# A change to a kernel

A Trainium2 kernel in raw Bass. Each change is traced through the code before it is run; then its result is given, and at the end why.

## The inputs

From the reference program:

~~~python
kernel_name = 'mk_gnn_preln_d1_gnn_r64_f679d0'
~~~

The reference program's inputs, by name, type and shape:

~~~text
x: float32 [100000, 128]
src: int32 [50000]
dst: int32 [50000]
edge_attr_16: float32 [50000, 16]
edge_type_2: int32 [50000]
L0_gnn_W1: float32 [146, 128]
L0_gnn_b1: float32 [128]
L0_gnn_W2: float32 [128, 128]
L0_gnn_b2: float32 [128]
L0_gnn_Ws: float32 [128, 128]
L0_gnn_bs: float32 [128]
L0_gnn_gamma: float32 [128]
L0_gnn_beta: float32 [128]
~~~

## The kernel

This version passes the check below. Parts that the changes do not touch are left out, as marked.

~~~python
from contextlib import ExitStack
import numpy as np
import concourse.bass as bass
from concourse import mybir
P = 128
D = 128
N = 100000
E = 50000
EF = 16
TYPES = 2
G = 4
BLK = G * P
EB = -(-E // BLK)
ET = EB * G
EP = EB * BLK
NB = -(-N // BLK)
NP = NB * BLK
PAIR = 2 * P
PAIRS = NP // PAIR
ROW = D + 4
DST = D
QL = 32
QH = -(-PAIRS // QL)
PAIR_BITS, QL_BITS = 8, 5
# ... lines 25 to 30 stand in the diff
C_BASE = C_SLOT + PAIR
# ... lines 32 to 40 stand in the diff
        self.turn, self.slot = turn, slot
    @property
    def n(self):
        return self.turn * U + self.slot
    def back(self, k):
        return Step(self.turn + (self.slot - k) // U, (self.slot - k) % U)
    def use(self, ring):
        return self.turn * (U // ring) + self.slot // ring
    def exists(self, total):
        return not isinstance(self.turn, int) or 0 <= self.n < total
def run_blocks(eng, total, lag, step):
    turns = total // U
    for n in range(PEEL * U):
        step(Step(n // U, n % U))
    with eng.Fori(PEEL, turns) as turn:
        for slot in range(U):
# ... lines 57 to 67 stand in the diff
    ctx = ExitStack()
    with ctx:
        def sb(name, shape, dt=f32):
            return ctx.enter_context(nc.sbuf_tensor(name, shape, dt))
        def pb(name, shape, dt=f32):
            return ctx.enter_context(nc.psum_tensor(name, shape, dt))
        def sem(name):
            return ctx.enter_context(nc.semaphore(name))
        cst = sb("cst", [P, C_END])
        ident = cst[:, C_ID:C_ID + P]
        slot_of = cst[:, C_SLOT:C_SLOT + PAIR]
        tri = cst[:, C_TRI:C_TRI + P]
# ... lines 80 to 86 left out
        gamma_bc = sb("gamma_bc", [P, D])
        beta_bc = sb("beta_bc", [P, D])
        pick_rows = sb("pick_rows", [P, P], bf16)
        bs_parts = sb("bs_parts", [P, BLK], bf16)
        bs_hi = sb("bs_hi", [P, BLK], bf16)
        bs_rest = sb("bs_rest", [P, BLK])
        src_sb = sb("src_sb", [P, ET], i32)
        dst_sb = sb("dst_sb", [P, ET], i32)
        next_sb = sb("next_sb", [P, ET], i32)
        dst_f = sb("dst_f", [P, ET])
        next_f = sb("next_f", [P, ET])
        q_int = sb("q_int", [P, 2, ET], i32)
# ... lines 99 to 104 stand in the diff
        upto = sb("upto", [QH, QL])
        total = sb("total", [QH, 2])
        offset = sb("offset", [QH, 2])
        is_sorted = sb("is_sorted", [QH, 2])
        tab_f = sb("tab_f", [QH, QL, 2])
        tab_i = sb("tab_i", [QH, QL, 2], i32)
        table = sb("table", [1, QH * QL * 2], i32)
# ... lines 112 to 121 stand in the diff
        xn = sb("xn", [P, 2, G, D])
        hT = sb("hT", [D, 2, BLK])
# ... lines 124 to 149 stand in the diff
        s_x = [sem(f"x_loaded{i}") for i in range(U)]
        s_win = [sem(f"windows_loaded{i}") for i in range(R)]
        s_winx = [sem(f"extra_windows_loaded{i}") for i in range(4)]
        s_out = [sem(f"out_stored{i}") for i in range(R)]
        s_set = sem("setup_chain")
        s_passed = sem("waits_passed")
# ... lines 156 to 162 stand in the diff
        e_idx = sem("edge_indices")
        e_stats = sem("edge_stats")
        e_mom = sem("edge_moments")
# ... lines 166 to 182 stand in the diff
        n_sel = sem("node_sel")
        n_xb = sem("node_x_beta")
        n_u = sem("node_u")
        n_r = sem("node_r")
        n_stats2 = sem("node_stats2")
# ... lines 188 to 194 stand in the diff
        def extra_slot(s, q):
            return 2 * (s.slot % 2) + q
        def wait_ahead(eng, semaphore, value):
            eng.wait_ge(semaphore, value)
            eng.sem_inc(s_passed, 1)
        def load_table(eng, s):
            row = table[0:1, bass.ds(s.n * 4, 4)]
            _, v = nc.values_load_multi_w_load_instructions(
                row, engines=[eng.engine], min_val=0, max_val=EP,
                skip_runtime_bounds_check_because="the table's entries are at most EP by its construction")
            return v
        block = ctx.enter_context(nc.Block())
        @block.sync
        def _(sp):
            sp.dma_start(src_sb[:, :], src).then_inc(s_idx, 16)
# ... lines 210 to 215 stand in the diff
            sp.dma_start(w2_sb[:, :], w2).then_inc(s_w, 16)
            sp.dma_start(b1_col[:, :], b1).then_inc(s_w, 16)
            sp.dma_start(b2_bc[:, :], b2.partition_broadcast(P)).then_inc(s_w, 16)
            sp.dma_start(ws_sb[:, :], ws).then_inc(s_w, 16)
# ... lines 220 to 233 stand in the diff
                    sp.dma_start(msg_store[bass.ds(m.n, 1), :, :, :].rearrange("a p g r -> (a p) g r"),
                                 msg[:, m.slot % R, :, :]).then_inc(s_mst[m.slot % R], 16)
            run_blocks(sp, EB, 3, edge_step)
# ... lines 237 to 242 stand in the diff
            sp.wait_ge(s_tab, 16)
            sp.wait_ge(s_pad, 16)
            for i in range(R):
                sp.wait_ge(s_mst[i], 16 * len(range(i, EB, R)))
# ... lines 247 to 249 left out
            def node_step(s):
                if s.exists(NB):
# ... lines 252 to 266 stand in the diff
                        es = extra_slot(e, q)
                        with sp.If(v[2 * q + 1] > 0):
                            with sp.Fori(0, v[2 * q + 1]) as c:
                                sp.wait_ge(x_used[es], sp.snap(doubles[es]) + 1)
                                first = nc.s_assert_within(
                                    v[2 * q] + P + c * (2 * P), 0, EP,
                                    skip_runtime_bounds_check_because="windows past the first start before EP")
                                sp.dma_start(win_x[:, es, :, :],
# ... lines 275 to 286 stand in the diff
        def _(pool):
            nc.gpsimd.memset(pad_rows[:, :, :], -1.0).then_inc(s_fill, 1)
            pool.wait_ge(s_idx, 16)
            def edge_step(s):
                free = s.back(U)
                if free.exists(EB):
                    pool.wait_ge(e_norm, free.n + 1)
                nc.gpsimd.tensor_copy(idx[:, s.slot, :], src_sb[:, bass.ds(s.n * G, G)]).then_inc(e_idx, 1)
                wait_ahead(pool, e_idx, s.n + 1)
                for g in range(G):
                    pool.indirect_dma_start(
                        out=xg[:, s.slot, g, :], out_offset=None, in_=x,
                        in_offset=bass.IndirectOffsetOnAxis(ap=idx[:, s.slot, g:g + 1], axis=0),
                    ).then_inc(s_gather[s.slot], 16)
# ... lines 301 to 338 stand in the diff
                    if h.back(2).exists(NB):
                        act.wait_ge(n_u, h.back(2).n + 1)
# ... lines 341 to 358 stand in the diff
            def link(ins):
                chain[0] += 1
                ins.then_inc(s_set, 1)
                dve.wait_ge(s_set, chain[0])
            nc.vector.memset(msg[:, :, :, :], 0.0)
            link(nc.vector.memset(ones[:, :], 1.0))
            dve.wait_ge(s_w, 160)
            dve.wait_ge(s_cst, 16)
            nc.vector.tensor_copy(pick_rows[:, :], cst[:, C_ROWS:C_ROWS + P])
            link(nc.vector.tensor_copy(bs_hi[:, :], bs_bc[:, :]))
            nc.vector.tensor_copy(bs_parts[0:32, :], bs_hi[0:32, :])
            link(nc.vector.tensor_tensor(bs_rest[:, :], bs_bc[:, :], bs_hi[:, :], ALU.subtract))
            link(nc.vector.tensor_copy(bs_hi[:, :], bs_rest[:, :]))
            nc.vector.tensor_copy(bs_parts[32:64, :], bs_hi[32:64, :])
# ... lines 373 to 378 stand in the diff
                                    ALU.bitwise_and)
            nc.vector.tensor_copy(dst_f[:, :], dst_sb[:, :])
            link(nc.vector.tensor_copy(next_f[:, :], next_sb[:, :]))
            nc.vector.tensor_copy(q_f[:, :, :], q_int[:, :, :])
            link(nc.vector.tensor_tensor(next_f[:, :], next_f[:, :], dst_f[:, :], ALU.is_lt))
            nc.vector.tensor_reduce(falls[:, 0:1], next_f[:, :], axis=AX.X, op=ALU.add)
            nc.vector.tensor_reduce(falls[:, 1:2], next_f[:, :], axis=AX.X, op=ALU.add)
            for hot, k, n in ((hot_h, 0, QH), (hot_l, 1, QL)):
                last = nc.vector.tensor_tensor(hot[:, :, :], q_f[:, k, :].unsqueeze(2).to_broadcast([P, ET, n]),
                                               cst[:, C_QL:C_QL + n].unsqueeze(1).to_broadcast([P, ET, n]), ALU.is_equal)
            last.then_inc(s_hot, 1)
            def edge_step(s):
                if s.exists(EB):
                    dve.wait_ge(s_gather[s.slot], (s.turn + 1) * (16 * G))
                    for g in range(G):
                        last = nc.vector.bn_stats(stats[:, s.slot % 2, g, :], xg[:, s.slot, g, :])
                    last.then_inc(e_stats, 1)
# ... lines 396 to 422 stand in the diff
                        dve.wait_ge(s_mst[m.slot % R], m.use(R) * 16)
                    nc.vector.tensor_copy(msg[:, m.slot % R, :, DST], dst_f[:, bass.ds(m.n * G, G)])
# ... lines 425 to 439 stand in the diff
            link(nc.vector.tensor_scalar(tab_f[:, :, 1], count[:, :], total[:, 0:1], float(P - 1), ALU.max, ALU.add))
            link(nc.vector.tensor_copy(tab_i[:, :, :], tab_f[:, :, :]))
            nc.vector.tensor_scalar(tab_i[:, :, 1], tab_i[:, :, 1], 8, None, ALU.arith_shift_right).then_inc(s_tabi, 1)
            dve.wait_ge(s_tab, 16)
# ... lines 444 to 493 stand in the diff
                            with dve.Fori(0, v[2 * q + 1]):
                                done = dve.snap(doubles[es])
# ... lines 496 to 547 stand in the diff
                    if s.back(2).exists(EB):
                        pe.wait_ge(e_h, s.back(2).n + 1)
# ... lines 550 to 559 stand in the diff
                    pe.wait_ge(e_h, z.n + 1)
                    nc.tensor.matmul(ps_z[z.slot % 2][:, :], w1_x[:, :], hT[:, z.slot % 2, :], start=False, stop=True)\
                      .then_inc(e_z, 1)
                m = s.back(2)
                if m.exists(EB):
                    pe.wait_ge(e_t, m.n + 1)
                    if m.back(2).exists(EB):
                        pe.wait_ge(e_msg, m.back(2).n + 1)
                    for g in range(G):
                        last = nc.tensor.matmul(ps_m[m.slot % 2][:, g * D:(g + 1) * D],
# ... lines 570 to 577 stand in the diff
            for reg in doubles:
                pe.reg_mov(reg, 0)
            for i in range(4):
                pe.sem_inc(x_used[i], 1)
            def node_step(s):
                if s.exists(NB):
                    pe.wait_ge(n_norm, s.n + 1)
                    if s.back(2).exists(NB):
                        pe.wait_ge(n_h, s.back(2).n + 1)
                    else:
                        pe.wait_ge(e_h, EB)
                    for g in range(G):
                        last = nc.tensor.transpose(ps_t[s.slot % 2][:, g * P:(g + 1) * P], xn[:, s.slot % 2, g, :], ident)
                    last.then_inc(n_tr, 1)
                u = s.back(1)
                if u.exists(NB):
                    v = load_table(pe, u)
                    ps_u = ps_m[u.slot % 2]
                    if u.back(2).exists(NB):
                        pe.wait_ge(n_r, u.back(2).n + 1)
                    else:
                        pe.wait_ge(e_msg, EB)
# ... lines 600 to 604 left out
                    for q in range(2):
                        es = extra_slot(u, q)
                        with pe.If(v[2 * q + 1] > 0):
                            with pe.Fori(0, v[2 * q + 1]) as c:
                                pe.wait_ge(x_sel[es], pe.snap(doubles[es]) + 1)
                                for w in range(2):
                                    for k in range(2):
                                        g = 2 * q + k
                                        last = nc.tensor.matmul(ps_u[:, g * D:(g + 1) * D],
                                                                sel_x[:, es, w, k * P:(k + 1) * P], win_x[:, es, w, 0:D],
                                                                start=False, stop=False)
                                last.then_inc(x_used[es], 1)
                                pe.reg_add(doubles[es], doubles[es], 1)
                    pe.wait_ge(n_sel, u.n + 1)
                    for q in range(2):
                        for k in range(2):
                            g = 2 * q + k
                            last = nc.tensor.matmul(ps_u[:, g * D:(g + 1) * D], sel[:, u.slot % 2, q, k * P:(k + 1) * P],
                                                    win[:, u.slot % R, q, 0:D], start=False, stop=(g == G - 1))
                    last.then_inc(n_u, 1)
            run_blocks(pe, NB, 1, node_step)
def kernel(x, src, dst, edge_attr_16, edge_type_2, L0_gnn_W1, L0_gnn_b1, L0_gnn_W2, L0_gnn_b2, L0_gnn_Ws, L0_gnn_bs,
# ... lines 627 to 629 left out
    def padded(a, rows, fill=0):
        a = np.asarray(a)
        whole = np.full((rows,) + a.shape[1:], fill, a.dtype)
# ... lines 633 to 639 stand in the diff
    consts[:, C_SLOT:C_SLOT + PAIR] = np.arange(PAIR).reshape(P, 2).T.reshape(1, PAIR)
    consts[:, C_BASE:C_BASE + PAIRS] = -np.arange(0, NP, PAIR)
# ... lines 642 to 652 stand in the diff
    arrays = {f"in_{k}": np.ascontiguousarray(a) for k, a in arrays.items()}
    nc = bacc.Bacc("TRN2", target_bir_lowering=False, num_devices=1)
    args = [nc.dram_tensor(k, a.shape, mybir.dt.from_np(a.dtype), kind="ExternalInput").ap() for k, a in arrays.items()]
    out = nc.dram_tensor("out", (NP, D), mybir.dt.float32, kind="ExternalOutput").ap()
    build(nc, *args, out)
    result = run_bass_kernel_spmd(nc, [arrays], core_ids=[0])
    return result.results[0]["out"][:N]
~~~

## The check

Each version is built for the chip and then run in the instruction-level simulator with its race detector on. The run must end, and the outputs must be finite and agree with the reference within bounds. A version can fail by a data race, a semaphore race, a deadlock, NaN or inf, wrong values, a read of memory that it has not written, or a refusal by the build. The simulator fills memory that was never written with NaN and refuses most reads of bytes that still belong to an earlier tile.

## Change 1, to the kernel above

~~~diff
--- before.py
+++ after.py
@@ -25,6 +25,7 @@
 EPS = 1e-5
 U = 8
 R = 4
+DVE_TILES = 3
 PEEL = 1
 C_ID = 0
 C_SLOT = C_ID + P
@@ -32,9 +33,12 @@
 C_QL = C_BASE + PAIRS
 C_TRI = C_QL + QL
 C_ROWS = C_TRI + P
-C_TYPE = C_ROWS + P
-C_EPS = C_TYPE + 1
-C_END = C_EPS + 1
+C_EPS = C_ROWS + P
+C_DIAG = C_EPS + 1
+C_FOLD = C_DIAG + G * QL
+C_END = C_FOLD + QH
+SEG = ET // G
+assert NB == 2 * EB and SEG <= P and G * QH <= P
 assert 1 << PAIR_BITS == PAIR and 1 << QL_BITS == QL and QH <= P
 class Step:
     def __init__(self, turn, slot):
@@ -57,11 +61,12 @@
             step(Step(turn, slot))
     for n in range(turns * U, total + lag):
         step(Step(n // U, n % U))
-def build(nc, x, src, dst, dst_next, type_rows, ef_rows, w1, b1, w2, b2, ws, bs, gamma, beta, consts, out):
+def build(nc, x, src, dst, dst_next, types, ef_rows, w1, b1, w2, b2, ws, bs, gamma, beta, consts, out):
     f32, bf16, i32 = mybir.dt.float32, mybir.dt.bfloat16, mybir.dt.int32
     ALU, ACT = mybir.AluOpType, mybir.ActivationFunctionType
     AX = mybir.AxisListType
     messages = nc.dram_tensor("messages", (EP + 2 * P, ROW), f32, kind="Internal").ap()
+    hot_types = nc.dram_tensor("hot_types", (TYPES, ET, P), f32, kind="Internal").ap()
     msg_store = messages[0:EP, :].rearrange("(p b g) r -> b p g r", p=P, g=G)
     x_rows = x.rearrange("(b q p k) d -> b p q (k d)", q=2, p=P, k=2)
     out_rows = out.rearrange("(b q p k) d -> b p q (k d)", q=2, p=P, k=2)
@@ -99,6 +104,10 @@
         q_f = sb("q_f", [P, 2, ET])
         hot_h = sb("hot_h", [P, ET, QH], bf16)
         hot_l = sb("hot_l", [P, ET, QL], bf16)
+        type_sb = sb("type_sb", [P, ET], i32)
+        type_hot = sb("type_hot", [P, TYPES, ET])
+        type_turned = sb("type_turned", [SEG, TYPES, G * P])
+        counts = sb("counts", [G * QH, G * QL])
         falls = sb("falls", [P, 2])
         ones = sb("ones", [P, P])
         count = sb("count", [QH, QL])
@@ -112,10 +121,15 @@
         pad_rows = sb("pad_rows", [P, 2, ROW])
         xg = sb("xg", [P, U, G, D])
         idx = sb("idx", [P, U, G], i32)
-        ty = sb("ty", [TYPES, R, BLK], i32)
         ez = sb("ez", [TYPES + EF, R, BLK])
         msg = sb("msg", [P, R, G, ROW])
         stats = sb("stats", [P, 2, G, 6])
+        shift = sb("shift", [P, 2, G])
+        x_stats = sb("x_stats", [P, 2, 2 * G, 6])
+        x_moments = sb("x_moments", [P, 2, 2 * G, 2])
+        x_mv = sb("x_mv", [P, NB * G, 2])
+        x_rstd = sb("x_rstd", [P, NB * G])
+        x_shift = sb("x_shift", [P, NB * G])
         moments = sb("moments", [P, R, G, 2])
         std = sb("std", [P, R, G])
         rstd = sb("rstd", [P, 2, G])
@@ -124,26 +138,31 @@
         tT = sb("tT", [D, 2, BLK])
         xb = sb("xb", [P, U, G, D])
         win = sb("win", [P, R, 2, ROW])
+        rel = sb("rel", [P, R, 2])
         sel = sb("sel", [P, 2, 2, PAIR])
         win_x = sb("win_x", [P, 4, 2, ROW])
         sel_x = sb("sel_x", [P, 4, 2, PAIR])
-        r = sb("r", [P, R, G, D])
+        r = sb("r", [P, U, G, D])
         stats2 = sb("stats2", [P, 2, G, 6])
         moments2 = sb("moments2", [P, R, G, 2])
         std2 = sb("std2", [P, R, G])
-        rstd2 = sb("rstd2", [P, 2, G])
+        rstd2 = sb("rstd2", [P, R, G])
+        shift2 = sb("shift2", [P, R, G])
         y = sb("y", [P, R, G, D])
         ps_t = [pb(f"ps_t{i}", [D, BLK]) for i in range(2)]
         ps_z = [pb(f"ps_z{i}", [D, BLK]) for i in range(2)]
         ps_m = [pb(f"ps_m{i}", [P, BLK]) for i in range(2)]
         ps_q = pb("ps_q", [QH, BLK])
+        ps_h = pb("ps_h", [G * QH, G * QL])
         s_idx = sem("src_loaded")
         s_lists = sem("dst_loaded")
         s_cst = sem("consts_loaded")
         s_w = sem("weights_loaded")
         s_gather = [sem(f"gathered{i}") for i in range(U)]
         s_ez = [sem(f"edge_feats_loaded{i}") for i in range(R)]
-        s_ty = [sem(f"types_loaded{i}") for i in range(R)]
+        s_types = sem("types_list_loaded")
+        s_turned = sem("types_turned_stored")
+        s_xa = [sem(f"x_loaded_for_stats{i}") for i in range(U)]
         s_mst = [sem(f"messages_stored{i}") for i in range(R)]
         s_pad = sem("pad_rows_stored")
         s_tab = sem("table_ready")
@@ -156,7 +175,13 @@
         s_fill = sem("fills_done")
         s_bias = sem("bias_parts_ready")
         s_hot = sem("one_hots_ready")
+        s_thot = sem("types_hot")
+        s_ttr = sem("types_transposed")
+        s_tcp = sem("types_turned")
         s_hist = sem("histogram_ready")
+        s_folded = sem("histogram_masked")
+        s_xstd = sem("x_std_ready")
+        s_xnorm = sem("x_rstd_and_shift_ready")
         s_tot = sem("totals_ready")
         s_off = sem("offsets_ready")
         s_tabi = sem("table_computed")
@@ -166,17 +191,16 @@
         e_std = sem("edge_std")
         e_rstd = sem("edge_rstd")
         e_norm = sem("edge_normed")
-        e_type = sem("edge_types_hot")
+        x_st = sem("x_block_stats")
+        x_mo = sem("x_block_moments")
+        x_kept = sem("x_block_moments_kept")
+        e_rinv = sem("edge_inverse_std")
         e_tr = sem("edge_transposed")
         e_h = sem("edge_hT")
         e_z = sem("edge_z")
         e_t = sem("edge_tT")
         e_m = sem("edge_m")
         e_msg = sem("edge_msg")
-        n_stats = sem("node_stats")
-        n_mom = sem("node_moments")
-        n_std = sem("node_std")
-        n_rstd = sem("node_rstd")
         n_norm = sem("node_normed")
         n_tr = sem("node_transposed")
         n_h = sem("node_hT")
@@ -188,7 +212,10 @@
         n_mom2 = sem("node_moments2")
         n_std2 = sem("node_std2")
         n_rstd2 = sem("node_rstd2")
-        n_cen = sem("node_centred")
+        n_fac2 = sem("node_rstd2_shift2")
+        n_ln = [sem(f"node_normalised{i}") for i in range(2)]
+        n_gam = sem("node_times_gamma")
+        n_rel = sem("node_rel")
         n_y = sem("node_y")
         x_sel = [sem(f"extra_sel{i}") for i in range(4)]
         x_used = [sem(f"extra_used{i}") for i in range(4)]
@@ -210,6 +237,7 @@
             sp.dma_start(dst_sb[:, :], dst).then_inc(s_lists, 16)
             sp.dma_start(next_sb[:, :], dst_next).then_inc(s_lists, 16)
             sp.dma_start(cst[:, :], consts).then_inc(s_cst, 16)
+            sp.dma_start(type_sb[:, :], types).then_inc(s_types, 16)
             sp.dma_start(w1_x[:, :], w1[0:D, :]).then_inc(s_w, 16)
             sp.dma_start(w1_e[0:TYPES, :], w1[D + EF:D + EF + TYPES, :]).then_inc(s_w, 16)
             sp.dma_start(w1_e[TYPES:TYPES + EF, :], w1[D:D + EF, :]).then_inc(s_w, 16)
@@ -220,14 +248,26 @@
             sp.dma_start(bs_bc[:, :], bs.partition_broadcast(P)).then_inc(s_w, 16)
             sp.dma_start(gamma_bc[:, :], gamma.partition_broadcast(P)).then_inc(s_w, 16)
             sp.dma_start(beta_bc[:, :], beta.partition_broadcast(P)).then_inc(s_w, 16)
+            sp.wait_ge(s_tcp, 1)
+            for k in range(TYPES):
+                sp.dma_start(hot_types[k].rearrange("(c t) p -> t c p", c=G),
+                             type_turned[:, k, :].rearrange("t (c p) -> t c p", c=G)).then_inc(s_turned, 16)
+            sp.wait_ge(s_turned, 16 * TYPES)
+            def load_x(ring, slot, n):
+                sp.dma_start(xb[:, slot, :, :].rearrange("p (q k) d -> p q (k d)", q=2),
+                             x_rows[bass.ds(n, 1), :, :, :].rearrange("a p q f -> (a p) q f")).then_inc(ring[slot], 16)
             def edge_step(s):
                 if s.exists(EB):
                     if s.back(R).exists(EB):
                         sp.wait_ge(e_z, s.back(R).n + 1)
-                    sp.dma_start(ty[:, s.slot % R, :], type_rows[bass.ds(s.n, 1), :, :].rearrange("a t e -> (a t) e"))\
-                      .then_inc(s_ty[s.slot % R], 16)
+                    sp.dma_start(ez[0:TYPES, s.slot % R, :].rearrange("k (t p) -> k t p", t=G),
+                                 hot_types[:, bass.ds(s.n * G, G), :]).then_inc(s_ez[s.slot % R], 16)
                     sp.dma_start(ez[TYPES:, s.slot % R, :], ef_rows[bass.ds(s.n, 1), :, :].rearrange("a t e -> (a t) e"))\
                       .then_inc(s_ez[s.slot % R], 16)
+                    if s.back(R).exists(EB):
+                        sp.wait_ge(x_mo, s.back(R).n + 1)
+                    for i in range(2):
+                        load_x(s_xa, (2 * s.slot + i) % U, s.n * 2 + i)
                 m = s.back(3)
                 if m.exists(EB):
                     sp.wait_ge(e_msg, m.n + 1)
@@ -237,6 +277,9 @@
             sp.wait_ge(s_fill, 1)
             sp.dma_start(messages[EP:EP + 2 * P, :].rearrange("(p k) r -> p k r", k=2), pad_rows[:, :, :])\
               .then_inc(s_pad, 16)
+            sp.wait_ge(x_mo, EB)
+            for n in range(U):
+                load_x(s_x, n, n)
             sp.wait_ge(s_tabi, 1)
             sp.dma_start(table[:, :].rearrange("o (a b) -> o a b", a=QH), tab_i[:, :, :].rearrange("a b c -> a (b c)"))\
               .then_inc(s_tab, 16)
@@ -252,15 +295,14 @@
                     free = s.back(U)
                     if free.exists(NB):
                         sp.wait_ge(n_y, free.n + 1)
-                    sp.dma_start(xb[:, s.slot, :, :].rearrange("p (q k) d -> p q (k d)", q=2),
-                                 x_rows[bass.ds(s.n, 1), :, :, :].rearrange("a p q f -> (a p) q f")).then_inc(s_x[s.slot], 16)
+                        load_x(s_x, s.slot, s.n)
                     v = load_table(sp, s)
                     if s.back(R).exists(NB):
                         sp.wait_ge(n_u, s.back(R).n + 1)
                     for q in range(2):
                         sp.dma_start(win[:, s.slot % R, q, :], messages[bass.ds(v[2 * q], P), :])\
                           .then_inc(s_win[s.slot % R], 16)
-                e = s.back(3)
+                e = s.back(2)
                 if e.exists(NB):
                     v = load_table(sp, e)
                     for q in range(2):
@@ -275,12 +317,12 @@
                                              messages[bass.ds(first, 2 * P), :]
                                              .rearrange("(k p) r -> p k r", k=2)).then_inc(s_winx[es], 16)
                                 sp.reg_add(doubles[es], doubles[es], 1)
-                o = s.back(6)
+                o = s.back(8)
                 if o.exists(NB):
                     sp.wait_ge(n_y, o.n + 1)
                     sp.dma_start(out_rows[bass.ds(o.n, 1), :, :, :].rearrange("a p q f -> (a p) q f"),
                                  y[:, o.slot % R, :, :].rearrange("p (q k) d -> p q (k d)", q=2)).then_inc(s_out[o.slot % R], 16)
-            run_blocks(sp, NB, 6, node_step)
+            run_blocks(sp, NB, 8, node_step)
             for i in range(R):
                 sp.wait_ge(s_out[i], 16 * len(range(i, NB, R)))
         @block.gpsimd
@@ -301,38 +343,77 @@
             run_blocks(pool, EB, 0, edge_step)
             pool.wait_ge(s_w, 160)
             def node_step(s):
-                pool.wait_ge(n_norm, s.n + 1)
-                nc.gpsimd.tensor_tensor(xb[:, s.slot, :, :], xb[:, s.slot, :, :],
-                                        beta_bc[:, :].unsqueeze(1).to_broadcast([P, G, D]), ALU.add).then_inc(n_xb, 1)
-            run_blocks(pool, NB, 0, node_step)
+                if s.exists(NB):
+                    pool.wait_ge(s_win[s.slot % R], (s.use(R) + 1) * 32)
+                    if s.back(R).exists(NB):
+                        pool.wait_ge(n_sel, s.back(R).n + 1)
+                    nc.gpsimd.tensor_tensor(rel[:, s.slot % R, :], win[:, s.slot % R, :, DST],
+                                            cst[:, bass.ds(s.n * 2 + C_BASE, 2)], ALU.add).then_inc(n_rel, 1)
+                b = s.back(1)
+                if b.exists(NB):
+                    pool.wait_ge(n_norm, b.n + 1)
+                    nc.gpsimd.tensor_tensor(xb[:, b.slot, :, :], xb[:, b.slot, :, :],
+                                            beta_bc[:, :].unsqueeze(1).to_broadcast([P, G, D]), ALU.add)\
+                      .then_inc(n_xb, 1)
+                o = s.back(5)
+                if o.exists(NB):
+                    for sem_ in n_ln:
+                        pool.wait_ge(sem_, o.n + 1)
+                    nc.gpsimd.tensor_tensor(r[:, o.slot, :, :], r[:, o.slot, :, :],
+                                            gamma_bc[:, :].unsqueeze(1).to_broadcast([P, G, D]), ALU.mult)\
+                      .then_inc(n_gam, 1)
+            run_blocks(pool, NB, 5, node_step)
         @block.scalar
         def _(act):
             act.wait_ge(s_w, 160)
             act.wait_ge(s_cst, 16)
             def standard_deviation(to, of):
                 return nc.scalar.activation(to, of, ACT.Sqrt, bias=cst[:, C_EPS:C_EPS + 1])
+            def normalise(to, of, scale, shift_):
+                return nc.scalar.activation(to, of, ACT.Identity, bias=shift_, scale=scale)
             def edge_step(s):
                 if s.exists(EB):
                     act.wait_ge(e_mom, s.n + 1)
+                    if s.back(R).exists(EB):
+                        act.wait_ge(e_rstd, s.back(R).n + 1)
                     standard_deviation(std[:, s.slot % R, :], moments[:, s.slot % R, :, 1]).then_inc(e_std, 1)
-                h = s.back(1)
+                n = s.back(1)
+                if n.exists(EB):
+                    act.wait_ge(e_rstd, n.n + 1)
+                    if n.back(2).exists(EB):
+                        act.wait_ge(e_tr, n.back(2).n + 1)
+                    for g in range(G):
+                        last = normalise(xn[:, n.slot % 2, g, :], xg[:, n.slot, g, :], rstd[:, n.slot % 2, g:g + 1],
+                                         shift[:, n.slot % 2, g:g + 1])
+                    last.then_inc(e_norm, 1)
+                h = s.back(2)
                 if h.exists(EB):
                     act.wait_ge(e_tr, h.n + 1)
                     if h.back(2).exists(EB):
                         act.wait_ge(e_z, h.back(2).n + 1)
                     nc.scalar.activation(hT[:, h.slot % 2, :], ps_t[h.slot % 2][:, :], ACT.Relu).then_inc(e_h, 1)
-                z = s.back(2)
+                z = s.back(3)
                 if z.exists(EB):
                     act.wait_ge(e_z, z.n + 1)
                     if z.back(2).exists(EB):
                         act.wait_ge(e_m, z.back(2).n + 1)
                     nc.scalar.activation(tT[:, z.slot % 2, :], ps_z[z.slot % 2][:, :], ACT.Relu, bias=b1_col[:, 0:1])\
                       .then_inc(e_t, 1)
-            run_blocks(act, EB, 2, edge_step)
+            run_blocks(act, EB, 3, edge_step)
+            act.wait_ge(x_kept, EB)
+            standard_deviation(x_rstd[:, :], x_mv[:, :, 1]).then_inc(s_xstd, 1)
+            act.wait_ge(s_xnorm, 1)
             def node_step(s):
                 if s.exists(NB):
-                    act.wait_ge(n_mom, s.n + 1)
-                    standard_deviation(std[:, s.slot % R, :], moments[:, s.slot % R, :, 1]).then_inc(n_std, 1)
+                    act.wait_ge(s_x[s.slot], (s.turn + 1) * 16)
+                    if s.back(2).exists(NB):
+                        act.wait_ge(n_tr, s.back(2).n + 1)
+                    else:
+                        act.wait_ge(e_tr, EB)
+                    for g in range(G):
+                        last = normalise(xn[:, s.slot % 2, g, :], xb[:, s.slot, g, :], x_rstd[:, bass.ds(s.n * G + g, 1)],
+                                         x_shift[:, bass.ds(s.n * G + g, 1)])
+                    last.then_inc(n_norm, 1)
                 h = s.back(1)
                 if h.exists(NB):
                     act.wait_ge(n_tr, h.n + 1)
@@ -341,18 +422,27 @@
                     else:
                         act.wait_ge(e_z, EB)
                     nc.scalar.activation(hT[:, h.slot % 2, :], ps_t[h.slot % 2][:, :], ACT.Relu).then_inc(n_h, 1)
+                u = s.back(2)
+                if u.exists(NB):
+                    act.wait_ge(n_u, u.n + 1)
+                    if u.back(U).exists(NB):
+                        act.wait_ge(n_y, u.back(U).n + 1)
+                    nc.scalar.activation(r[:, u.slot, :, :].rearrange("p g d -> p (g d)"), ps_m[u.slot % 2][:, :],
+                                         ACT.Relu).then_inc(n_r, 1)
                 f = s.back(3)
                 if f.exists(NB):
                     act.wait_ge(n_mom2, f.n + 1)
+                    if f.back(R).exists(NB):
+                        act.wait_ge(n_rstd2, f.back(R).n + 1)
                     standard_deviation(std2[:, f.slot % R, :], moments2[:, f.slot % R, :, 1]).then_inc(n_std2, 1)
-                u = s.back(2)
-                if u.exists(NB):
-                    act.wait_ge(n_u, u.n + 1)
-                    if u.back(R).exists(NB):
-                        act.wait_ge(n_y, u.back(R).n + 1)
-                    nc.scalar.activation(r[:, u.slot % R, :, :].rearrange("p g d -> p (g d)"), ps_m[u.slot % 2][:, :],
-                                         ACT.Relu).then_inc(n_r, 1)
-            run_blocks(act, NB, 3, node_step)
+                o = s.back(4)
+                if o.exists(NB):
+                    act.wait_ge(n_fac2, o.n + 1)
+                    for g in range(DVE_TILES, G):
+                        last = normalise(r[:, o.slot, g, :], r[:, o.slot, g, :], rstd2[:, o.slot % R, g:g + 1],
+                                         shift2[:, o.slot % R, g:g + 1])
+                    last.then_inc(n_ln[1], 1)
+            run_blocks(act, NB, 4, node_step)
         @block.vector
         def _(dve):
             chain = [0]
@@ -373,6 +463,14 @@
             link(nc.vector.tensor_tensor(bs_rest[:, :], bs_rest[:, :], bs_hi[:, :], ALU.subtract))
             nc.vector.tensor_copy(bs_parts[64:96, :], bs_rest[64:96, :])
             nc.vector.tensor_copy(bs_parts[96:128, :], bs_rest[96:128, :]).then_inc(s_bias, 1)
+            dve.wait_ge(s_types, 16)
+            for k in range(TYPES):
+                last = nc.vector.tensor_scalar(type_hot[:, k, :], type_sb[:, :], float(k), None, ALU.is_equal)
+            last.then_inc(s_thot, 1)
+            dve.wait_ge(s_ttr, 1)
+            for k in range(TYPES):
+                last = nc.vector.tensor_copy(type_turned[:, k, :], ps_z[k][0:SEG, :])
+            last.then_inc(s_tcp, 1)
             dve.wait_ge(s_lists, 32)
             nc.vector.tensor_scalar(q_int[:, 0, :], dst_sb[:, :], PAIR_BITS + QL_BITS, None, ALU.arith_shift_right)
             nc.vector.tensor_scalar(q_int[:, 1, :], dst_sb[:, :], PAIR_BITS, QL - 1, ALU.arith_shift_right,
@@ -396,27 +494,26 @@
                 n = s.back(1)
                 if n.exists(EB):
                     if n.back(2).exists(EB):
-                        dve.wait_ge(e_tr, n.back(2).n + 1)
+                        dve.wait_ge(e_norm, n.back(2).n + 1)
                     dve.wait_ge(e_std, n.n + 1)
-                    nc.vector.reciprocal(rstd[:, n.slot % 2, :], std[:, n.slot % R, :]).then_inc(e_rstd, 1)
+                    nc.vector.reciprocal(rstd[:, n.slot % 2, :], std[:, n.slot % R, :]).then_inc(e_rinv, 1)
                 if s.exists(EB):
                     wait_ahead(dve, e_stats, s.n + 1)
                     for g in range(G):
                         last = nc.vector.bn_aggr(moments[:, s.slot % R, g, :], stats[:, s.slot % 2, g, :])
                     last.then_inc(e_mom, 1)
                 if n.exists(EB):
-                    dve.wait_ge(e_rstd, n.n + 1)
-                    for g in range(G):
-                        last = nc.vector.tensor_scalar(xn[:, n.slot % 2, g, :], xg[:, n.slot, g, :],
-                                                       moments[:, n.slot % R, g, 0:1], rstd[:, n.slot % 2, g:g + 1],
-                                                       ALU.subtract, ALU.mult)
-                    last.then_inc(e_norm, 1)
-                    dve.wait_ge(s_ty[n.slot % R], (n.use(R) + 1) * 16)
-                    if n.back(R).exists(EB):
-                        dve.wait_ge(e_z, n.back(R).n + 1)
-                    nc.vector.tensor_scalar(ez[0:TYPES, n.slot % R, :], ty[:, n.slot % R, :], type_id[:, 0:1], None,
-                                            ALU.is_equal).then_inc(e_type, 1)
-                m = s.back(4)
+                    dve.wait_ge(e_rinv, n.n + 1)
+                    nc.vector.scalar_tensor_tensor(shift[:, n.slot % 2, :], moments[:, n.slot % R, :, 0], -1.0,
+                                                   rstd[:, n.slot % 2, :], ALU.mult, ALU.mult).then_inc(e_rstd, 1)
+                if s.exists(EB):
+                    for i in range(2):
+                        slot = (2 * s.slot + i) % U
+                        dve.wait_ge(s_xa[slot], (s.turn * 2 + ((2 * s.slot + i) // U + 1)) * 16)
+                        for g in range(G):
+                            last = nc.vector.bn_stats(x_stats[:, s.slot % 2, i * G + g, :], xb[:, slot, g, :])
+                    last.then_inc(x_st, 1)
+                m = s.back(5)
                 if m.exists(EB):
                     dve.wait_ge(e_m, m.n + 1)
                     if m.back(R).exists(EB):
@@ -425,15 +522,33 @@
                     nc.vector.tensor_tensor(msg[:, m.slot % R, :, 0:D],
                                             ps_m[m.slot % 2][:, :].rearrange("p (g d) -> p g d", g=G),
                                             b2_bc[:, :].unsqueeze(1).to_broadcast([P, G, D]), ALU.add).then_inc(e_msg, 1)
-            type_id = cst[0:TYPES, C_TYPE:C_TYPE + 1]
-            run_blocks(dve, EB, 4, edge_step)
+                if s.exists(EB):
+                    wait_ahead(dve, x_st, s.n + 1)
+                    for g in range(2 * G):
+                        last = nc.vector.bn_aggr(x_moments[:, s.slot % 2, g, :], x_stats[:, s.slot % 2, g, :])
+                    last.then_inc(x_mo, 1)
+                k = s.back(1)
+                if k.exists(EB):
+                    dve.wait_ge(x_mo, k.n + 1)
+                    nc.vector.tensor_copy(x_mv[:, bass.ds(k.n * 2 * G, 2 * G), :], x_moments[:, k.slot % 2, :, :])\
+                      .then_inc(x_kept, 1)
+            run_blocks(dve, EB, 5, edge_step)
+            dve.wait_ge(x_kept, EB)
+            dve.wait_ge(s_xstd, 1)
+            link(nc.vector.reciprocal(x_rstd[:, :], x_rstd[:, :]))
+            nc.vector.scalar_tensor_tensor(x_shift[:, :], x_mv[:, :, 0], -1.0, x_rstd[:, :], ALU.mult, ALU.mult)\
+              .then_inc(s_xnorm, 1)
             dve.wait_ge(s_hist, 1)
-            nc.vector.tensor_copy(count[:, :], ps_q[:, 0:QL])
-            link(nc.vector.tensor_scalar(is_sorted[:, :], ps_q[:, QL:QL + 2], 1.0, None, ALU.is_equal))
+            nc.vector.tensor_tensor(counts[:, :], ps_h[:, :], cst[0:G * QH, C_DIAG:C_DIAG + G * QL], ALU.mult)\
+              .then_inc(s_folded, 1)
+            dve.wait_ge(s_hist, 2)
+            nc.vector.tensor_reduce(count[:, :], ps_q[:, 0:G * QL].rearrange("a (t b) -> a b t", t=G), axis=AX.X,
+                                    op=ALU.add)
+            link(nc.vector.tensor_scalar(is_sorted[:, :], ps_q[:, G * QL:G * QL + 2], 1.0, None, ALU.is_equal))
             link(nc.vector.tensor_tensor_scan(upto[:, :], ones[0:QH, 0:QL], count[:, :], 0.0, ALU.mult, ALU.add))
             nc.vector.tensor_copy(total[:, :], upto[:, QL - 1:QL].to_broadcast([QH, 2])).then_inc(s_tot, 1)
             dve.wait_ge(s_off, 1)
-            link(nc.vector.tensor_copy(offset[:, :], ps_q[:, QL + 2:QL + 4]))
+            link(nc.vector.tensor_copy(offset[:, :], ps_q[:, G * QL + 2:G * QL + 4]))
             link(nc.vector.tensor_tensor(upto[:, :], upto[:, :], count[:, :], ALU.subtract))
             nc.vector.tensor_scalar(tab_f[:, :, 0], upto[:, :], offset[:, 0:1], is_sorted[:, 0:1], ALU.add, ALU.mult)
             link(nc.vector.tensor_scalar(total[:, :], is_sorted[:, :], -float(EP), float(EP), ALU.mult, ALU.add))
@@ -444,50 +559,41 @@
             doubles = [dve.alloc_register(f"dve_doubles{i}") for i in range(4)]
             for reg in doubles:
                 dve.reg_mov(reg, 0)
-            def select(s, q, to, window):
+            def select_extra(s, q, to, window):
                 return nc.vector.tensor_scalar(to, slot_of, window[:, DST:DST + 1],
                                                cst[:, bass.ds(s.n * 2 + C_BASE + q, 1)], ALU.subtract, ALU.is_equal)
             def node_step(s):
-                if s.exists(NB):
-                    dve.wait_ge(s_x[s.slot], (s.turn + 1) * 16)
-                    for g in range(G):
-                        last = nc.vector.bn_stats(stats[:, s.slot % 2, g, :], xb[:, s.slot, g, :])
-                    last.then_inc(n_stats, 1)
-                n = s.back(1)
-                if n.exists(NB):
-                    if n.back(2).exists(NB):
-                        dve.wait_ge(n_tr, n.back(2).n + 1)
-                    else:
-                        dve.wait_ge(e_tr, EB)
-                    dve.wait_ge(n_std, n.n + 1)
-                    nc.vector.reciprocal(rstd[:, n.slot % 2, :], std[:, n.slot % R, :]).then_inc(n_rstd, 1)
-                if s.exists(NB):
-                    wait_ahead(dve, n_stats, s.n + 1)
-                    for g in range(G):
-                        last = nc.vector.bn_aggr(moments[:, s.slot % R, g, :], stats[:, s.slot % 2, g, :])
-                    last.then_inc(n_mom, 1)
-                if n.exists(NB):
-                    dve.wait_ge(n_rstd, n.n + 1)
-                    for g in range(G):
-                        last = nc.vector.tensor_scalar(xn[:, n.slot % 2, g, :], xb[:, n.slot, g, :],
-                                                       moments[:, n.slot % R, g, 0:1], rstd[:, n.slot % 2, g:g + 1],
-                                                       ALU.subtract, ALU.mult)
-                    last.then_inc(n_norm, 1)
                 f = s.back(3)
                 if f.exists(NB):
                     dve.wait_ge(n_r, f.n + 1)
                     for g in range(G):
-                        last = nc.vector.bn_stats(stats2[:, f.slot % 2, g, :], r[:, f.slot % R, g, :])
+                        last = nc.vector.bn_stats(stats2[:, f.slot % 2, g, :], r[:, f.slot, g, :])
                     last.then_inc(n_stats2, 1)
-                w = s.back(2)
+                o = s.back(4)
+                if o.exists(NB):
+                    dve.wait_ge(n_std2, o.n + 1)
+                    if o.back(R).exists(NB):
+                        dve.wait_ge(n_gam, o.back(R).n + 1)
+                    nc.vector.reciprocal(rstd2[:, o.slot % R, :], std2[:, o.slot % R, :]).then_inc(n_rstd2, 1)
+                if f.exists(NB):
+                    wait_ahead(dve, n_stats2, f.n + 1)
+                    for g in range(G):
+                        last = nc.vector.bn_aggr(moments2[:, f.slot % R, g, :], stats2[:, f.slot % 2, g, :])
+                    last.then_inc(n_mom2, 1)
+                if o.exists(NB):
+                    dve.wait_ge(n_rstd2, o.n + 1)
+                    nc.vector.scalar_tensor_tensor(shift2[:, o.slot % R, :], moments2[:, o.slot % R, :, 0], -1.0,
+                                                   rstd2[:, o.slot % R, :], ALU.mult, ALU.mult).then_inc(n_fac2, 1)
+                w = s.back(1)
                 if w.exists(NB):
-                    v = load_table(dve, w)
-                    dve.wait_ge(s_win[w.slot % R], (w.use(R) + 1) * 32)
+                    dve.wait_ge(n_rel, w.n + 1)
                     if w.back(2).exists(NB):
                         dve.wait_ge(n_u, w.back(2).n + 1)
                     for q in range(2):
-                        last = select(w, q, sel[:, w.slot % 2, q, :], win[:, w.slot % R, q, :])
+                        last = nc.vector.tensor_scalar(sel[:, w.slot % 2, q, :], slot_of, rel[:, w.slot % R, q:q + 1],
+                                                       None, ALU.is_equal)
                     last.then_inc(n_sel, 1)
+                    v = load_table(dve, w)
                     for q in range(2):
                         es = extra_slot(w, q)
                         with dve.If(v[2 * q + 1] > 0):
@@ -496,52 +602,36 @@
                                 dve.wait_ge(s_winx[es], (done + 1) * 16)
                                 dve.wait_ge(x_used[es], done + 1)
                                 for i in range(2):
-                                    last = select(w, q, sel_x[:, es, i, :], win_x[:, es, i, :])
+                                    last = select_extra(w, q, sel_x[:, es, i, :], win_x[:, es, i, :])
                                 last.then_inc(x_sel[es], 1)
                                 dve.reg_add(doubles[es], doubles[es], 1)
-                if f.exists(NB):
-                    wait_ahead(dve, n_stats2, f.n + 1)
-                    for g in range(G):
-                        last = nc.vector.bn_aggr(moments2[:, f.slot % R, g, :], stats2[:, f.slot % 2, g, :])
-                    last.then_inc(n_mom2, 1)
-                o = s.back(4)
                 if o.exists(NB):
-                    if o.back(2).exists(NB):
-                        dve.wait_ge(n_y, o.back(2).n + 1)
-                    dve.wait_ge(n_std2, o.n + 1)
-                    nc.vector.reciprocal(rstd2[:, o.slot % 2, :], std2[:, o.slot % R, :]).then_inc(n_rstd2, 1)
-                    for g in range(G):
-                        last = nc.vector.scalar_tensor_tensor(r[:, o.slot % R, g, :], r[:, o.slot % R, g, :],
-                                                              moments2[:, o.slot % R, g, 0:1], gamma_bc[:, :],
-                                                              ALU.subtract, ALU.mult)
-                    last.then_inc(n_cen, 1)
-                    dve.wait_ge(n_xb, o.n + 1)
-                    if o.back(R).exists(NB):
-                        dve.wait_ge(s_out[o.slot % R], o.use(R) * 16)
-                    dve.wait_ge(n_rstd2, o.n + 1)
-                    dve.wait_ge(n_cen, o.n + 1)
-                    for g in range(G):
-                        last = nc.vector.scalar_tensor_tensor(y[:, o.slot % R, g, :], r[:, o.slot % R, g, :],
-                                                              rstd2[:, o.slot % 2, g:g + 1], xb[:, o.slot, g, :], ALU.mult, ALU.add)
-                    last.then_inc(n_y, 1)
-            run_blocks(dve, NB, 4, node_step)
+                    dve.wait_ge(n_fac2, o.n + 1)
+                    for g in range(DVE_TILES):
+                        last = nc.vector.tensor_scalar(r[:, o.slot, g, :], r[:, o.slot, g, :],
+                                                       rstd2[:, o.slot % R, g:g + 1], shift2[:, o.slot % R, g:g + 1],
+                                                       ALU.mult, ALU.add)
+                    last.then_inc(n_ln[0], 1)
+                y_ = s.back(6)
+                if y_.exists(NB):
+                    dve.wait_ge(n_gam, y_.n + 1)
+                    dve.wait_ge(n_xb, y_.n + 1)
+                    if y_.back(R).exists(NB):
+                        dve.wait_ge(s_out[y_.slot % R], y_.use(R) * 16)
+                    nc.vector.tensor_tensor(y[:, y_.slot % R, :, :], r[:, y_.slot, :, :], xb[:, y_.slot, :, :], ALU.add)\
+                      .then_inc(n_y, 1)
+            run_blocks(dve, NB, 6, node_step)
         @block.tensor
         def _(pe):
+            pe.wait_ge(s_cst, 16)
+            pe.wait_ge(s_thot, 1)
+            for k in range(TYPES):
+                for c in range(G):
+                    last = nc.tensor.transpose(ps_z[k][0:SEG, c * P:(c + 1) * P], type_hot[:, k, c * SEG:(c + 1) * SEG],
+                                               ident)
+            last.then_inc(s_ttr, 1)
+            pe.wait_ge(s_w, 160)
             pe.wait_ge(s_hot, 1)
-            HU = 4
-            hist = ps_q[:, 0:QL]
-            for t in range(HU):
-                nc.tensor.matmul(hist, hot_h[:, t, :], hot_l[:, t, :], start=(t == 0), stop=False)
-            with pe.Fori(1, ET // HU - 1) as i:
-                for t in range(HU):
-                    nc.tensor.matmul(hist, hot_h[:, bass.ds(i * HU + t, 1), :].rearrange("p a b -> p (a b)"),
-                                     hot_l[:, bass.ds(i * HU + t, 1), :].rearrange("p a b -> p (a b)"),
-                                     start=False, stop=False)
-            for t in range(ET - HU, ET):
-                nc.tensor.matmul(hist, hot_h[:, t, :], hot_l[:, t, :], start=False, stop=(t == ET - 1))
-            nc.tensor.matmul(ps_q[:, QL:QL + 2], ones[:, 0:QH], falls[:, :], start=True, stop=True).then_inc(s_hist, 1)
-            pe.wait_ge(s_w, 160)
-            pe.wait_ge(s_cst, 16)
             def edge_step(s):
                 if s.exists(EB):
                     pe.wait_ge(e_norm, s.n + 1)
@@ -550,10 +640,13 @@
                     for g in range(G):
                         last = nc.tensor.transpose(ps_t[s.slot % 2][:, g * P:(g + 1) * P], xn[:, s.slot % 2, g, :], ident)
                     last.then_inc(e_tr, 1)
+                    whole = isinstance(s.turn, int)
+                    nc.tensor.matmul(ps_h[:, :], hot_h[:, bass.ds(s.n * G, G), :].rearrange("p t a -> p (t a)"),
+                                     hot_l[:, bass.ds(s.n * G, G), :].rearrange("p t a -> p (t a)"),
+                                     start=(whole and s.n == 0), stop=(whole and s.n == EB - 1))
                 z = s.back(1)
                 if z.exists(EB):
-                    pe.wait_ge(e_type, z.n + 1)
-                    pe.wait_ge(s_ez[z.slot % R], (z.use(R) + 1) * 16)
+                    pe.wait_ge(s_ez[z.slot % R], (z.use(R) + 1) * 32)
                     if z.back(2).exists(EB):
                         pe.wait_ge(e_t, z.back(2).n + 1)
                     nc.tensor.matmul(ps_z[z.slot % 2][:, :], w1_e[:, :], ez[:, z.slot % R, :], start=True, stop=False)
@@ -570,8 +663,13 @@
                                                 tT[:, m.slot % 2, g * P:(g + 1) * P], w2_sb[:, :], start=True, stop=True)
                     last.then_inc(e_m, 1)
             run_blocks(pe, EB, 2, edge_step)
+            nc.tensor.matmul(ps_q[:, G * QL:G * QL + 2], ones[:, 0:QH], falls[:, :], start=True, stop=True)\
+              .then_inc(s_hist, 1)
+            pe.wait_ge(s_folded, 1)
+            nc.tensor.matmul(ps_q[:, 0:G * QL], cst[0:G * QH, C_FOLD:C_FOLD + QH], counts[:, :], start=True, stop=True)\
+              .then_inc(s_hist, 1)
             pe.wait_ge(s_tot, 1)
-            nc.tensor.matmul(ps_q[:, QL + 2:QL + 4], tri[0:QH, 0:QH], total[:, :], start=True, stop=True).then_inc(s_off, 1)
+            nc.tensor.matmul(ps_q[:, G * QL + 2:G * QL + 4], tri[0:QH, 0:QH], total[:, :], start=True, stop=True).then_inc(s_off, 1)
             pe.wait_ge(s_bias, 1)
             pe.wait_ge(s_tab, 16)
             doubles = [pe.alloc_register(f"pe_doubles{i}") for i in range(4)]
@@ -633,7 +731,6 @@
         whole[:len(a)] = a
         return whole
     dst_all = padded(dst, EP + 1, -1)
-    types = padded(edge_type_2, EP).reshape(P, EB, G).transpose(1, 2, 0).reshape(EB, 1, BLK)
     feats = padded(edge_attr_16, EP).reshape(P, EB, G, EF).transpose(1, 3, 2, 0).reshape(EB, EF, BLK)
     consts = np.zeros((P, C_END), np.float32)
     consts[:, C_ID:C_ID + P] = np.eye(P)
@@ -642,11 +739,12 @@
     consts[:, C_QL:C_QL + QL] = np.arange(QL)
     consts[:, C_TRI:C_TRI + P] = np.triu(np.ones((P, P)), 1)
     consts[[0, 32, 64], C_ROWS:C_ROWS + P] = 1.0
-    consts[:, C_TYPE] = np.arange(P)
     consts[:, C_EPS] = EPS
+    consts[:G * QH, C_DIAG:C_DIAG + G * QL] = np.kron(np.eye(G), np.ones((QH, QL)))
+    consts[:G * QH, C_FOLD:C_FOLD + QH] = np.tile(np.eye(QH), (G, 1))
     arrays = {
         "x": padded(x, NP), "src": padded(src, EP).reshape(P, ET), "dst": dst_all[:EP].reshape(P, ET),
-        "dst_next": dst_all[1:].reshape(P, ET), "types": np.repeat(types, TYPES, axis=1), "feats": feats,
+        "dst_next": dst_all[1:].reshape(P, ET), "types": padded(edge_type_2, EP).reshape(P, ET), "feats": feats,
         "w1": L0_gnn_W1, "b1": np.asarray(L0_gnn_b1).reshape(D, 1), "w2": L0_gnn_W2, "b2": L0_gnn_b2, "ws": L0_gnn_Ws,
         "bs": np.tile(np.asarray(L0_gnn_bs), G), "gamma": L0_gnn_gamma, "beta": L0_gnn_beta, "consts": consts,
     }
~~~

### Trace

1. Hunks in order.
- Constants: adds DVE_TILES=3, C_DIAG, C_FOLD, SEG; drops C_TYPE.
- Arguments: `types` [P, ET] replaces repeated rows; new DRAM tensor `hot_types`.
- SBUF: adds type_sb, type_hot, type_turned, counts, shift, x_stats, x_moments, x_mv, x_rstd, x_shift, rel, shift2. r goes to U slots, rstd2 to R; ty is dropped.
- PSUM: adds ps_h.
- Semaphores: adds s_types, s_turned, s_xa, x_st, x_mo, x_kept, e_rinv, n_fac2, n_ln, n_gam, n_rel and others.
- SP: type transposed store, x loads inside `edge_step`, a preload of s_x, node lags of 2 and 8.
- Pool: rel, beta add, gamma multiply.
- ScalarE: edge normalise at lag 1, the rest shifted; node normalise and tile 3.
- VectorE: types setup, x statistics in the edge loop, messages at lag 5, histogram fold, new node step.
- TensorE: type transposes, histogram per edge block, fold matmul.
- Host: constants and arrays.

2. Sizes. EB = 98, ET = 392, EP = 50176, NB = 196, PAIRS = 392, QH = 13, SEG = 98. The asserts read 196 == 196, 98 <= 128 and 52 <= 128, and all hold. PSUM: ps_t, ps_z and ps_m take six banks, ps_q a seventh, ps_h [52, 128] fp32 (512 B) an eighth. That fits exactly.

3. SBUF growth is about 21 KiB net. The large items (hot_l 25088, xg, xb and r at 16384 each, hot_h 10192, x_mv with its two companions 12544, and the rest) add to roughly 202,000 B against about 212,992 usable. Some declarations (lines 80-86) are left out, so this is not an exact total, but roughly 11,000 B of room remain.

4. Does the type setup start? SP issues ten weight loads (160 on s_w), s_cst and s_types before `sp.wait_ge(s_tcp, 1)`. VectorE passes s_w and s_cst, then s_types, and raises s_thot. TensorE waits for s_cst and s_thot, transposes [128, 98] pieces into `ps_z[k][0:SEG, ...]`, and raises s_ttr. VectorE copies and raises s_tcp. No circle here. SP then stores and waits for s_turned >= 32, so the DRAM reads of `hot_types` follow full completion counts, which is the rule the Trainium skill's DMA page gives for a dependent DMA.

5. Layout of the types: hot_types[k][c*98+t][p] holds types[p, c*98+t] == k. Block n reads rows n*4..n*4+3 into column t*128+p, the order the old host array had. ez then gets 32 per use, matching `(z.use(R) + 1) * 32`.

6. Histogram: ps_h starts at n = 0 (peeled, an int) and stops at n = 97 (tail, an int). Its bank has no other group. The falls matmul raises s_hist to 1 after it, and TensorE matmuls complete in program order, so `dve.wait_ge(s_hist, 1)` covers ps_h.

7. x loads in the edge loop. Step s writes xb slots (2s) % 8 and (2s+1) % 8, so the ring repeats after four steps. SP guards with `sp.wait_ge(x_mo, s.back(R).n + 1)`. VectorE waits for `(s.turn * 2 + ((2 * s.slot + i) // U + 1)) * 16`: step 0 slot 0 gives 16, step 4 slot 0 gives 32. Step 12 (turn 1, slot 4) gives (2+2)*16 = 64, the fourth load of slot 0. The counts agree.

8. Does VectorE's new dependence on SP form a circle with SP's dependence on VectorE? SP's `edge_step` ends with the unchanged `m = s.back(3)` and `sp.wait_ge(e_msg, m.n + 1)`. So SP step 3 has m = 0 and waits for e_msg >= 1 before SP can go to step 4. The only increment of e_msg is VectorE's message add, now under `m = s.back(5)`, so block 0's message comes in VectorE step 5.

9. Running VectorE by hand:
- Steps 0 to 3: s_xa for slots 0..7 at value 16 comes from SP steps 0..3, whose loads are issued before SP's e_msg wait. They pass, and x_mo reaches 4. m does not exist in any of them.
- Step 4: gather slot 4 is ready (Pool's `free` does not exist yet). Reciprocal for block 3 needs e_std >= 4, which ScalarE gives from e_mom. Aggregation and shift follow.
- Then, under `if s.exists(EB)`, i = 0: slot = (8 + 0) % 8 = 0, wait `s_xa[0] >= (0 + (8 // 8 + 1)) * 16 = 32`.
- The second increment on s_xa[0] belongs to SP step 4's `load_x`.

10. SP stands in step 3 at e_msg >= 1, whatever happens on TensorE and ScalarE: e_m can reach 1, yet VectorE has not arrived at the add. VectorE step 5 lies behind step 4, and even step 4's own message part comes after the s_xa wait and has m = -1. SP step 4 lies behind step 3. Circle: SP waits for e_msg, VectorE waits for s_xa[0].

11. Is there another source for either semaphore? s_xa is raised only through `load_x(s_xa, ...)` in SP's edge step; the later preload uses s_x. e_msg has one `then_inc`. Each engine's stream is in order and each wait blocks it, so no schedule escapes. The old code had messages at lag 4, and VectorE step 4 needed only s_ty of block 3 and no load from SP step 4. The new wait together with the lag of 5 closes the loop.

12. Remaining places, briefly. ScalarE's node step waits `n_y, u.back(U).n + 1`; in turn 1, slot 0 this is u.n = 6, back 8 = -2, value -1 from a register. The Trainium skill does not say how a negative threshold compares; it lies long after step 4. The extra windows' lag of 2 on SP also sits in the node phase, which is not reached.

13. Could the build object first? rel is made by a GpSimd add of two SBUF operands. The fold product in VectorE has a single PSUM input. The tensor_reduce reads ps_q with a strided pattern and writes fp32 count. The transposes are fp32 to fp32 PSUM. Nothing printed breaks an operand rule.

14. Weighing: the circle of steps 8 to 11 is certain and comes in the fifth edge step, before any output. The negative threshold is only possible and later. The forecast is a run that stops for ever, with SP at e_msg >= 1 and VectorE at s_xa[0] >= 32.

Verdict before the run: it deadlocks (chance of passing: 3 in 100).

### Result

The version deadlocked.

~~~text
DeadlockException: Deadlock detected!
simulate(): machine quiescent with 13 timeline(s) still parked — deadlock:
  Core 0: DVE waits for SP, SP waits for DVE.
  The program has branches, so an instruction said to be still to come may never run.
  Core 0: DVE is stuck at I-4195 (BNStats, kernel.py:514): x_loaded_for_stats0 (Sem118) is 16 and must be >= 32. SP I-93 (DMACopy, kernel.py:257) would add 16, but comes 3 instructions after I-88, where SP is stuck; 3 more instructions would add to it.
  Core 0: SP is stuck at I-88 (DMACopy, kernel.py:274): edge_msg (Sem182) is 0 and must be >= 1. DVE I-4244 (TensorTensor, kernel.py:522) would add 1, but comes 39 instructions after I-4195, where DVE is stuck; 
~~~

## Trying a fix

Steps 8 to 11 found it: SP I-88 is the store's e_msg wait, DVE I-4195 the read awaiting x_loaded_for_stats0 at 32. Loads run in step; messages lag five, so the store must lag five. Step 12's negative n_y threshold is mended by waiting from `s`.

~~~diff
--- before.py
+++ after.py
@@ -269,10 +269,10 @@
                     for i in range(2):
                         load_x(s_xa, (2 * s.slot + i) % U, s.n * 2 + i)
-                m = s.back(3)
+                m = s.back(5)
                 if m.exists(EB):
                     sp.wait_ge(e_msg, m.n + 1)
                     sp.dma_start(msg_store[bass.ds(m.n, 1), :, :, :].rearrange("a p g r -> (a p) g r"),
                                  msg[:, m.slot % R, :, :]).then_inc(s_mst[m.slot % R], 16)
-            run_blocks(sp, EB, 3, edge_step)
+            run_blocks(sp, EB, 5, edge_step)
             sp.wait_ge(s_fill, 1)
             sp.dma_start(messages[EP:EP + 2 * P, :].rearrange("(p k) r -> p k r", k=2), pad_rows[:, :, :])\
@@ -426,6 +426,6 @@
                 if u.exists(NB):
                     act.wait_ge(n_u, u.n + 1)
-                    if u.back(U).exists(NB):
-                        act.wait_ge(n_y, u.back(U).n + 1)
+                    if s.back(U).exists(NB):
+                        act.wait_ge(n_y, s.back(U).n + 1)
                     nc.scalar.activation(r[:, u.slot, :, :].rearrange("p g d -> p (g d)"), ps_m[u.slot % 2][:, :],
                                          ACT.Relu).then_inc(n_r, 1)
~~~

Before the loads of step s, SP now needs only message s-6, which VectorE adds in step s-1. The store of block m-4 is issued in SP step m+1, ahead of VectorE's reuse in step m+5. ScalarE's n_y wait becomes at least 1 in the loop and covers the older block; it needs only VectorE step s-2. The node phase has never run, so a hidden race or a wrong value there remains the main risk. Chance of passing: 80 in 100.

The patched version passed the check.

The pass confirms that with `m = s.back(5)` the edge loop drains and that the node phase finishes with right values; the patched version was not run on a chip. The patch cures the circle. "must lag five" is too exact: five is the smallest lag that works. The `n_y` hunk asks for two blocks more, which the load behind `s_x` already waits for in every step up to 195 (steps 196 and 197 have no such load), and no run tested it alone.

## Why change 1 failed

A wait blocks everything behind it in its engine's stream; the rule comes from the code and the message. The same `s.back(3)` stood in the passing kernel, where no VectorE wait before the add of block 0 needed a load from SP step 4. A chip would hang too, since by the Trainium skill's overview each engine has its own instruction stream and synchronises only through semaphores.

The trace in hindsight. The forecast was right, by the right cause; steps 8 to 10 decided it. Step 3, "about 21 KiB net", is false: the printed changes sum to 23,088 B, about 22.5 KiB. Its total rested on left-out lines; the patched version adds no buffer, so space is settled. Step 11, "together with the lag of 5 closes the loop", is false: at lag 4 the add in step 4 would still follow the s_xa wait, so that wait with `s.back(3)` on SP suffices (not run). Step 12's first doubt is recounted correctly: u.n = 6 gives threshold -1. The patched version lacks it, since its first loop value is 8 - 8 + 1 = 1; how -1 behaves was not run.

To carry over. When a change adds a wait on a load to one engine's pipelined step, compare the lags: check that the loading engine issues that load before it blocks on a result the waiting engine gives only later in its stream.
